# A change to a kernel

A Trainium2 kernel in raw Bass. Each change is traced through the code before it is run; then its result is given, and at the end why.

## The inputs

The reference program's inputs, by name, type and shape:

~~~text
L0_attn_x: float32 [2, 1024, 256]
L0_attn_W_K: float32 [16, 128, 256]
L0_attn_W_Q: float32 [16, 128, 256]
L0_attn_W_V: float32 [16, 128, 256]
L0_attn_W_O: float32 [256, 2048]
L0_ffn_router_weight: float32 [32, 256]
L0_ffn_e_score_correction_bias: float32 [32]
L0_ffn_gate_proj: float32 [32, 128, 256]
L0_ffn_up_proj: float32 [32, 128, 256]
L0_ffn_down_proj: float32 [32, 256, 128]
L0_ffn_shared_gate: float32 [256, 256]
L0_ffn_shared_up: float32 [256, 256]
L0_ffn_shared_down: float32 [256, 256]
~~~

## The kernel

This version passes the check below. Parts that the changes do not touch are left out, as marked.

~~~python
import concourse.bass as bass
import numpy as np
from concourse import mybir
from contextlib import ExitStack
F32 = mybir.dt.float32
F32R = mybir.dt.float32r
BF16 = mybir.dt.bfloat16
ALU = mybir.AluOpType
ACT = mybir.ActivationFunctionType
AX = mybir.AxisListType
P = 128
B, S, D = 2, 1024, 256
H, DH = 16, 128
E, I, SI = 32, 128, 256
G, TOPG, TOPK = 8, 4, 8
SCALE = 2.5
EPS = 1e-5
MASKED = 1.0e30
NEVER = -3.0e38
ND = D // P
NT = S // P
NQ = 512
NC = S // NQ
BC = NQ // P
PAIRS = H // 2
EX = E + SI // I
PAIR = """
# ... lines 28 to 32 left out
START = """
# ... lines 34 to 36 left out
MIDDLE = """
# ... lines 38 to 43 left out
ROUTE = """
# ... lines 45 to 50 left out
LAST = """
# ... lines 52 to 56 left out
def items(order):
    return [(w[0], *(int(i) for i in w[1:].split(".")), *([0] * ("." not in w))) for w in order.split()]
PROJ = [(1, "q", 0), (1, "k", 0), (1, "q", 1), (1, "k", 1),
        (0, "q", 0), (0, "k", 0), (0, "q", 1), (0, "k", 1)] + [(None, "v", n) for n in range(NT // 2)]
NX = len(PROJ)
X_OWN = 4
WARM = 52
ROWS = 2 * NT
TRS = 2 * (BC + NT)
BANKED = TRS + 2 * 2 * NC
NP = B * PAIRS
STATS, APPLY = 2 * BC + 1, BC + 4
TILES = 96
PT = TILES // 2
WORD = 16
BIG = 16384.0
GU = 2 * ND * I
RING, WC = 8, 2 * GU
PRE, WITH_PRE = 6, 5
PRE_LAST = EX - PRE * WITH_PRE
NEWTON = range(NC, B * NC + 2)
NS = B * NT
NTASK = NS + B * PT
LEAD, DEALT_BEHIND = 4, (26, 34, 42, 50)
NSH = SI // I
TAIL = 36
COMBINE = NT + PT + 6
LAST_ROUTED = NT + B * PT - 1
BY_DVE = 5
BY_PE = NT - BY_DVE
ADDS = NT * TOPK + BY_DVE * TOPK
YQ, XQ, GATHERS = 4, 4, 60
SCATTER_FROM, GATHER_FROM = 15, 15 + NT * TOPK // 2
def dealt():
    shared = [("s", 0, i) for i in range(NT)]
    result = shared[:LEAD]
    del shared[:LEAD]
    for u in range(B * PT):
        result.append(("m", *divmod(u, PT)))
        if u in DEALT_BEHIND:
            result.append(shared.pop(0))
    return result + shared + [("s", 1, i) for i in range(NT)]
TASKS = dealt()
def is_rows(g):
    return g < NTASK and TASKS[g][0] == "m"
def routed_at(u):
    return TASKS.index(("m", *divmod(u, PT)))
def step_items(n):
    result = [("A", n + 2, 0)] * (n + 2 < NTASK) + [("E", n + 4, 0)] * is_rows(n + 4)
    return result + [("B", n + 1, 0)] * (n + 1 < NTASK) + [("C", n, 0)]
# ... lines 107 to 120 left out
def tail_items():
    result, late = [], [("F", 1, k * NT + t) for k in range(TOPK) for t in range(BY_DVE)]
    for n in range(TAIL, NTASK):
        if n >= LAST_ROUTED:
            result += late[:BY_DVE]
            del late[:BY_DVE]
        result += step_items(n)
        if n >= COMBINE and 2 * (n - COMBINE) < NT * TOPK:
            result += [("F", 0, 2 * (n - COMBINE)), ("F", 0, 2 * (n - COMBINE) + 1)]
        if n > LAST_ROUTED:
            result += [("D", t, n - LAST_ROUTED - 1) for t in range(BY_DVE, NT)]
    return result + late + [("S", t, 0) for t in range(BY_DVE, NT)]
def woven(order, extra):
    result = list(order)
    for n, item in reversed(list(enumerate(extra))):
        result.insert((n + 1) * len(order) // (len(extra) + 1), item)
    return result
START, PAIR, MIDDLE = items(START), items(PAIR), items(MIDDLE)
ROUTE, LAST = items(ROUTE), items(LAST) + after_attention()
SLOTS = woven(PAIR, [("G", 0, n) for n in range(10)] + [("K", 0, 0), ("Q", 0, 0)])
DISPATCH = woven(PAIR, [("K", 0, n) for n in range(1, 7)] + [("J", 0, 0), ("Z", 0, 0)]
                 + [("K", 0, n) for n in range(7, 19)])
def flat(t):
    return t[:, :, :].rearrange("p a b -> p (a b)")
def walk(order):
    count = {"TW": 0, "V": 0, "XYLMQJZ": 0}
    for kind, k, n in order:
        group = next((g for g in count if kind in g), None)
        yield kind, k, n, count.get(group)
        if group:
            count[group] += 1
def count_of(order, what):
    return next(m for *item, m in walk(order) if tuple(item) == what)
def t_count(k, n):
    return [0, BC, BC + NT, 2 * BC + NT][k] + n
def uses(order):
    return sum(kind in "XYLMQJZ" for kind, _, _ in order)
def runs():
    result, x_before = [], uses(START)
    for first, end, order in [(0, PAIRS - 1, PAIR), (PAIRS - 1, PAIRS, MIDDLE), (PAIRS, PAIRS + 1, ROUTE),
                              (PAIRS + 1, PAIRS + 2, SLOTS), (PAIRS + 2, PAIRS + 3, DISPATCH),
                              (PAIRS + 3, NP - 1, PAIR),
                              (NP - 1, NP, LAST)]:
        result.append((first, end, order, x_before))
        x_before += (end - first) * uses(order)
    return result
RUNS = runs()
X_ROUTE, X_SLOTS, X_DISPATCH, X_LAST = RUNS[2][3], RUNS[3][3], RUNS[4][3], RUNS[-1][3]
def each_pair(engine, pair, unroll_from=NP, loop_to=NP):
    for first, end, order, x_before in RUNS:
        b = first // PAIRS
        if end - first == 1 or first >= unroll_from:
            for p in range(first, end):
                pair(b, p, order, (p - first) * NX + x_before)
        else:
            with engine.Fori(first, min(end, loop_to) if first < loop_to else end) as p:
                pair(b, p, order, (p - first) * NX + x_before)
            for p in range(loop_to, end) if first < loop_to else ():
                pair(b, p, order, (p - first) * NX + x_before)
def pow_count(q):
    return sum(5 if n in NEWTON else 1 for n in range(q))
def apply_count(q):
    return sum(BC if n in NEWTON else APPLY for n in range(q))
def norm_of(order, half):
    return half + B * NC if order in (ROUTE, LAST) else half
def gathered(i):
    return i % NT, i // NT
def scored(k):
    return ((k + 1) // 2) % 2, (k + 1) % 2, k == 3
def width(r):
    return P * (r + 1)
def first_column(r):
    return P if width(r) == NQ + P else 0
def key_cuts(r):
    cut = NQ - first_column(r)
    return [(0, min(cut, max(width(r), 2 * P)))] + [(cut, width(r))] * (width(r) > cut)
def layer(nc, x, w_a, w_b, w_o, router, bias, experts, out):
    with ExitStack() as ctx:
        build(nc, ctx, x, w_a, w_b, w_o, router, bias, experts, out)
def build(nc, ctx, x, w_a, w_b, w_o, router, bias, experts, out):
    def sb(name, shape, dt=F32, until=ctx):
        return until.enter_context(nc.sbuf_tensor(name, shape, dt))
    def sem(name):
        return ctx.enter_context(nc.semaphore("s_" + name))
    ws = nc.dram_tensor("ws", [EX, P, 2 * GU], F32, kind="Internal").ap()
    xs = [nc.dram_tensor(f"xs_{b}", [TILES * P, D], F32, kind="Internal").ap() for b in range(B)]
# ... lines 207 to 217 left out
    neg_max = sb("neg_max", [P, NT])
    row_sum, inv_sum = sb("row_sum", [P, NC, BC]), sb("inv_sum", [P, NC, BC])
    rw, bias_bc = sb("router_w", [P, ND, E]), sb("bias_bc", [P, E])
    rw_hi, rw_lo = sb("router_hi", [P, ND, E], F32R), sb("router_lo", [P, ND, E], F32R)
# ... lines 222 to 236 left out
    need = [sb(f"need{b}", [1, TOPK], mybir.dt.int32) for b in range(B)]
    owners = [sb(f"owners{b}", [1, TILES // WORD], mybir.dt.int32) for b in range(B)]
    bit, gain = sb("bit", [1, TILES]), sb("gain", [1, TILES])
    bits = sb("bits", [1, TILES // WORD])
    ends = [sb(f"ends{b}", [1, E], mybir.dt.int32) for b in range(B)]
    called = [sb(f"called{b}", [1, E], mybir.dt.int32) for b in range(B)]
    expT_b1, counts_b1 = raw_a[0:E, :], raw_b[:, 0:(NT + 1) * E]
    with ExitStack() as attention:
        prob = [sb(f"prob{c}", [P, BC, NQ * (c + 1)], F32, attention) for c in range(NC)]
        pT_hi = [sb(f"pT_hi{n}", [P, NQ], F32R, attention) for n in range(3)]
        pT_lo = [sb(f"pT_lo{n}", [P, NQ], F32R, attention) for n in range(3)]
        split_to = [sb(f"split_to{n}", [P, 2 * GU], F32R, attention) for n in range(2)]
        raw = [sb(f"raw{n}", [P, GU], F32, attention) for n in range(2)]
        sb("above_raw", [P, 1312], F32, attention)
        v_hi = [sb(f"v_hi{a}", [P, NT, DH], F32R, attention) for a in range(2)]
        v_lo = [sb(f"v_lo{a}", [P, NT, DH], F32R, attention) for a in range(2)]
        v_raw = sb("v_raw", [P, NT, DH], F32, attention)
        q_hi = [sb(f"q_hi{a}", [P, S], F32R, attention) for a in range(2)]
        q_lo = [sb(f"q_lo{a}", [P, S], F32R, attention) for a in range(2)]
        k_hi = [sb(f"k_hi{a}", [P, S], F32R, attention) for a in range(2)]
        k_lo = [sb(f"k_lo{a}", [P, S], F32R, attention) for a in range(2)]
        b_hi, b_lo = [sb(w, [P, 512], F32R, attention) for w in ("b_hi", "b_lo")]
        raw_o = sb("raw_o", [P, 2, D], F32, attention)
        o_hi = [sb(f"o_hi{a}", [P, D], F32R, attention) for a in range(2)]
        o_lo = [sb(f"o_lo{a}", [P, D], F32R, attention) for a in range(2)]
        pL_hi, pL_lo = [sb(w, [P, 2 * P], F32R, attention) for w in ("pL_hi", "pL_lo")]
        z_hi, z_lo = [sb(w, [P, NQ], F32R, attention) for w in ("z_hi", "z_lo")]
    with ExitStack() as routing:
        sb("below_split", [P, 6 * S + 6 * NQ], F32, routing)
        room_b0 = [sb(f"room{n}", [P, S], F32, routing) for n in range(3)]
        counts_b0 = sb("counts", [P, (NT + 1) * E], F32, routing)
        expT_b0 = sb("expT", [E, S], F32, routing)
    ring_cols = sb("ring", [P, RING * WC], F32R)
    above_ring = sb("above_ring", [P, 4 * D])
    shared_gu = [sb(f"shared_gu{n}", [P, 2 * GU], F32R)[:, :] for n in range(NSH)]
    shared_down = [sb(f"shared_down{n}", [P, D])[:, :] for n in range(NSH)]
    down_cols = sb("ring_down", [P, RING * D])
    ring_down = [down_cols[:, n * D:(n + 1) * D] for n in range(RING)]
    ring = [ring_cols[:, n * WC:(n + 1) * WC] for n in range(RING)]
    later = sb("later", [P, 4 * D])
    with ExitStack() as routing:
        room_b1 = [sb(f"late_room{n}", [P, S], F32, routing) for n in range(3)]
    yg = [sb(f"yg{n}", [P, D])[:, :] for n in range(24)]
    yg += [t[:, d, n * D:(n + 1) * D].bitcast(F32) for t in (xT_hi, xT_lo) for d in range(ND) for n in range(S // D)]
    yg += [t[:, n * D:(n + 1) * D] for t, count in ((later, 4), (above_ring, 4), (raw_a, 4)) for n in range(count)]
    yg += [xn[:, t, :] for t in range(NT)]
    xq = [sb(f"xq{n}", [P, 4, D])[:, :, :] for n in range(XQ)]
# ... lines 284 to 297 left out
    ps_s = [ctx.enter_context(nc.psum_tensor(f"ps_s{n}", [P, S], F32)) for n in range(2)]
    ps_t = [ctx.enter_context(nc.psum_tensor(f"ps_t{n}", [P, NQ], F32)) for n in range(2)]
    ps_z = ctx.enter_context(nc.psum_tensor("ps_z", [P, NQ], F32))
    ps_x = ctx.enter_context(nc.psum_tensor("ps_x", [P, NQ], F32))
    ps_gu = [ps_s[n][:, 0:NQ] for n in range(2)]
    ps_xT = [ps_s[n][:, NQ:] for n in range(2)]
    ps_hT = ps_t[0][:, 0:D]
    ps_sum = [bank[:, 0:D] for bank in (*ps_xT, ps_x)]
    ps_y = [ps_t[1][:, :], ps_z[:, :]]
    s_const, s_load = sem("const"), [sem(f"load{n}") for n in range(B * NT // 2)]
    s_in, s_router = sem("in"), sem("router")
    s_raw_a, s_raw_b = sem("raw_a"), sem("raw_b")
    s_raw_o = [sem(f"raw_o{a}") for a in range(2)]
    s_stats, s_pow, s_apply = sem("stats"), sem("pow"), sem("apply")
    s_a, s_b, s_v1 = sem("split_a"), sem("split_b"), sem("split_v1")
    s_o = [sem(f"split_o{a}") for a in range(2)]
    s_pool = sem("pool_hi")
    s_scores, s_row, s_max, s_exp = sem("scores"), sem("row"), sem("max"), sem("exp")
    s_bank, s_hi, s_bank_free = sem("bank"), sem("pT_hi"), sem("bank_free")
    s_pv = sem("pv")
    s_x, s_x_hi, s_x_free = sem("x"), sem("x_hi"), sem("x_free")
    s_z_hi, s_z_lo = sem("z_hi"), sem("z_lo")
    s_inv = sem("inv_sum")
    s_route, s_seen, s_slots, s_tables = sem("route"), sem("seen"), sem("slots"), sem("tables")
    s_zeroed, s_xs = sem("zeroed"), [sem(f"xs{b}") for b in range(B)]
    s_raw, s_pre = [sem(f"raw{n}") for n in range(2)], sem("pre_split")
    s_ws = [sem(f"ws{n}") for n in range(2)]
    s_ring, s_w = [sem(f"ring{n}") for n in range(RING)], sem("weights")
    s_xq, s_xT, s_xs_hi, s_xs_lo = [sem(f"xq{n}") for n in range(XQ)], sem("xT"), sem("xs_hi"), sem("xs_lo")
    s_gu, s_silu, s_h = sem("gu"), sem("silu"), sem("h")
    s_hT, s_hT_out = sem("hT"), sem("hT_out")
    s_y, s_y_out, s_y_add = sem("y"), sem("y_out"), sem("y_add")
    s_y_shared, s_shared = sem("y_shared"), sem("shared")
    s_ys = [sem(f"ys{n}") for n in range(YQ)]
    s_yg, s_acc = [sem(f"yg{n}") for n in range(GATHERS)], sem("acc")
    s_diagonal, s_sum = sem("diagonal"), sem("sum")
    s_need = sem("need")
    s_out = [sem(f"out{b}") for b in range(B)]
    MAX0, EXP0, BANK0, PV0, X0, O0 = 2, 2, 2, 3, 1, 1
    WS0, YS0 = 16, 16
    CONSTS = 23 + WORD
    X_SCORES = [X0 + x_before + count_of(order, ("M", b, 0)) + 1
                for b, (order, x_before) in enumerate([(ROUTE, X_ROUTE), (LAST, X_LAST)])]
    X_RANKS = [X0 + x_before + count_of(order, ("Q", b, 0)) + 1
               for b, (order, x_before) in enumerate([(SLOTS, X_SLOTS), (LAST, X_LAST)])]
    X_NEED = [X0 + x_before + count_of(order, ("Z", b, 0)) + 1
              for b, (order, x_before) in enumerate([(DISPATCH, X_DISPATCH), (LAST, X_LAST)])]
    X_TOKENS = X0 + X_LAST + count_of(LAST, ("Y", 2 * NC - 1, ND - 1)) + 1
    def done(g):
        what, b, i = TASKS[g]
        return (s_y, 2 * (b * PT + i) + 2) if what == "m" else (s_y_shared, b * NT + i + 1)
    def y_done(b, t):
        return b * TILES + t
    def load_x(engine, n):
        b, t = divmod(2 * n, NT)
        engine.dma_start(acc[:, 2 * n:2 * n + 2, :],
                         x[b, t * P:(t + 2) * P, :].rearrange("(t p) d -> p t d", p=P))\
            .then_inc(s_load[n], 16)
    block = ctx.enter_context(nc.Block())
    @block.sync
    def _(sp):
# ... lines 359 to 362 left out
        for n in range(2):
            sp.dma_start(raw[n][:, 0:GU], experts[n][:, 0:GU]).then_inc(s_raw[n], 16)
            sp.sem_inc(s_ws[n], WS0)
        sp.wait_ge(s_const, CONSTS)
        def store_split(e, p, k, last):
            sp.wait_ge(s_pre, p * PRE + k + 1)
            sp.dma_start(ws[e], split_to[k % 2][:, 0:2 * GU].bitcast(F32)).then_inc(s_ws[k % 2], 16)
            if not last:
                sp.dma_start(raw[k % 2][:, 0:GU], experts[e + 2][:, 0:GU]).then_inc(s_raw[k % 2], 16)
        def pair(p, now, then, count, fill):
            sp.wait_ge(s_a, 2 * (p + 1))
            if then is not None:
                sp.dma_start(raw_a[:, :], w_a[then]).then_inc(s_raw_a, 16)
            if count:
                store_split(p * PRE, p, 0, False)
            sp.wait_ge(s_o[1], p + O0)
            sp.dma_start(raw_o[:, 1, :], w_o[now * 2 + 1]).then_inc(s_raw_o[1], 16)
            for k in range(1, min(count, 3)):
                store_split(p * PRE + k, p, k, count < PRE and k >= count - 2)
            sp.wait_ge(s_b, p + 1)
            if then is not None:
# ... lines 384 to 401 left out
        def relay(b, place):
            sp.wait_ge(s_ring[place % RING if b == 0 else (-1 - place) % RING],
                       32 * (place // RING + (1 if b == 0 else E // RING)))
            sp.sem_inc(s_w, 1)
        def load(slot, which, wanted):
            sp.dma_start(ring[slot].bitcast(F32), ws[which], cond=wanted).then_inc(s_ring[slot], 16)
            sp.dma_start(ring_down[slot], experts[which][:, GU:], cond=wanted).then_inc(s_ring[slot], 16)
        def has_tokens(b, e):
            return sp.value_load(called[b][0:1, e:e + 1], min_val=0, max_val=1)
        def until_done(b, e):
            until = sp.value_load(ends[b][0:1, e:e + 1], min_val=0, max_val=TILES)
            sp.wait_ge(s_y, until + y_done(b, 0))
        sp.wait_ge(s_tables, 1)
        for n in range(NSH):
            sp.dma_start(shared_gu[n].bitcast(F32), ws[E + n]).then_inc(s_shared, 16)
            sp.dma_start(shared_down[n], experts[E + n][:, GU:]).then_inc(s_shared, 16)
        sp.wait_ge(s_pv, PV0 + NP * TRS)
        for e in range(E):
            wanted = has_tokens(0, e) if RING <= e < E - RING else None
# ... lines 421 to 446 left out
    def _(pool):
# ... lines 448 to 455 left out
        pool.affine_select(out=diagonal_keys, in_=diagonal_keys, compare_op=ALU.is_ge, fill=MASKED,
                           base=0, pattern=[[-1, P]], channel_multiplier=1).then_inc(s_const, 1)
        pool.sem_inc(s_o[1], O0)
        for signal in s_ys:
            pool.sem_inc(signal, YS0)
        def split(hi, lo, src, count, done):
            pool.tensor_tensor(hi, src, zero[:, 0:1].to_broadcast([P, src.shape[-1]]),
                               ALU.add).then_inc(s_pool, 1)
            pool.wait_ge(s_pool, count + 1)
            pool.tensor_tensor(lo, src, hi.bitcast(F32), ALU.subtract).then_inc(done, 1)
        def power(q):
            pool.wait_ge(s_stats, (q + 1) * STATS)
# ... lines 468 to 480 left out
            pool.tensor_tensor(scale[:, k, :], inv[:, k, :], tmp[:, k, :], ALU.mult).then_inc(s_pow, 1)
        def split_a(count):
            for part in range(2):
                at = slice(part * 512, (part + 1) * 512)
                split(a_hi[:, at], a_lo[:, at], raw_a[:, at], count + part, s_a)
        power(0)
        power(1)
        pool.wait_ge(s_apply, APPLY - BC)
        pool.wait_ge(s_raw_a, 16)
        split_a(0)
        pool.wait_ge(s_raw_b, 16)
        split(b_hi[:, :], b_lo[:, :], raw_b[:, :], 2, s_b)
        pool.wait_ge(s_raw_o[0], 16)
        split(o_hi[0][:, :], o_lo[0][:, :], raw_o[:, 0, :], 3, s_o[0])
        pool.wait_ge(s_in, 32)
        split(flat(rw_hi), flat(rw_lo), flat(rw), 4, s_router)
        pool.memset(pL_hi[:, 0:P].bitcast(F32), 0.0).then_inc(s_const, 1)
        pool.memset(pL_lo[:, 0:P].bitcast(F32), 0.0).then_inc(s_const, 1)
        pool.memset(flat(taken), 0.0).then_inc(s_const, 1)
        pool.memset(ones[:, :], 1.0).then_inc(s_const, 1)
        pool.memset(seen[:, 0, :], 0.0).then_inc(s_const, 1)
        pool.memset(tri[:, :], 1.0).then_inc(s_const, 1)
        pool.memset(below[:, :, :], 1.0).then_inc(s_const, 1)
        pool.memset(earlier[:, :, :], 1.0).then_inc(s_const, 1)
        pool.memset(gain[:, :], 0.0).then_inc(s_const, 1)
        for i in range(WORD):
            pool.memset(bit[:, :].rearrange("p (w i) -> p w i", i=WORD)[:, :, i],
                        float(2 ** (4 + i)) if i else 0.0).then_inc(s_const, 1)
        pool.iota(number_int, pattern=[[1, TILES]], base=0, channel_multiplier=0).then_inc(s_const, 1)
        pool.iota(thr_int, pattern=[[P, NT]], base=0, channel_multiplier=0).then_inc(s_const, 1)
        pool.wait_ge(s_const, 16 + 1 + WORD)
        pool.tensor_copy(number[:, :], number_int).then_inc(s_const, 1)
        pool.tensor_copy(thr[:, 1:], thr_int[:, 1:]).then_inc(s_const, 1)
        pool.memset(thr[:, 0:1], -1.0).then_inc(s_const, 1)
        pool.affine_select(out=tri[:, :], in_=tri[:, :], compare_op=ALU.is_gt, fill=0.0,
                           base=0, pattern=[[1, P]], channel_multiplier=-1).then_inc(s_const, 1)
        pool.affine_select(out=below[:, :, :], in_=below[:, :, :], compare_op=ALU.is_gt, fill=0.0,
                           base=0, pattern=[[1, E], [-1, E]], channel_multiplier=0).then_inc(s_const, 1)
        pool.affine_select(out=earlier[:, :, :], in_=earlier[:, :, :], compare_op=ALU.is_gt, fill=0.0,
                           base=0, pattern=[[1, G], [-1, G]], channel_multiplier=0).then_inc(s_const, 1)
        def split_v1(p, count, x_before):
            pool.wait_ge(s_x_free, x_before + X0)
            pool.wait_ge(s_pv, PV0 + p * TRS)
            split(flat(v_hi[1]), flat(v_lo[1]), flat(v_raw), count, s_v1)
        def split_o1(p, count):
            pool.wait_ge(s_raw_o[1], 16 * p + 16)
            pool.wait_ge(s_bank, p * BANKED + 1)
            split(o_hi[1][:, :], o_lo[1][:, :], raw_o[:, 1, :], count, s_o[1])
        def pre_split(p, k, count):
            pool.wait_ge(s_raw[k % 2], 16 * (PRE // 2 * p + k // 2) + 16)
            pool.wait_ge(s_ws[k % 2], 16 * (PRE // 2 * p + k // 2) + WS0)
            split(split_to[k % 2][:, 0:GU], split_to[k % 2][:, GU:2 * GU], raw[k % 2][:, 0:GU], count, s_pre)
        def scatter(b, i):
            t, k = divmod(i, TOPK)
            pool.indirect_dma_start(
                xs[b], bass.IndirectOffsetOnAxis(ap=slots[b][:, t, k:k + 1], axis=0),
                xn[:, t, :], None).then_inc(s_xs[b], 16)
        def paced_scatters(p, values, done):
            for n, v in enumerate(values):
                pool.wait_ge(s_pv, PV0 + p * TRS + v)
                scatter(0, (p - PAIRS - 3) * 16 + done + n)
        def pair(b, p, order, x_before):
# ... lines 543 to 579 left out
            pool.wait_ge(s_raw_o[0], 16 * p + 32)
            pool.wait_ge(s_pv, PV0 + p * TRS + t_count(2, 0) + 1)
            split(o_hi[0][:, :], o_lo[0][:, :], raw_o[:, 0, :], n + 1, s_o[0])
            n += 2
# ... lines 584 to 591 left out
        def behind_task(g):
            pool.wait_ge(*done(g))
        def gather(b, i):
            t, k = gathered(i)
            n = (b * NT * TOPK + i) % GATHERS
            pool.indirect_dma_start(
                yg[n], None, xs[b],
                bass.IndirectOffsetOnAxis(ap=slots[b][:, t, k:k + 1], axis=0)).then_inc(s_yg[n], 16)
# ... lines 600 to 620 left out
    def _(pe):
        pe.sem_inc(s_pv, PV0)
        pe.wait_ge(s_const, 6)
        for _ in range(WARM):
            pe.transpose(ps_t[0][:, 0:P], ident[:, :], ident[:, :])
        def three(to, w_hi, w_lo, m_hi, m_lo, start, stop, joins=False):
            pe.matmul(to, w_hi, m_hi, start=start, stop=False, skip_group_check=joins)
            pe.matmul(to, w_hi, m_lo, start=False, stop=False, skip_group_check=joins)
            return pe.matmul(to, w_lo, m_hi, start=False, stop=stop, skip_group_check=joins)
        def transpose_xn(q, d, bank):
            for t in range(BC):
                pe.wait_ge(s_apply, apply_count(q + 1) - BC + t + 1)
                last = pe.transpose(bank[:, t * P:(t + 1) * P],
                                    xn[:, q % NC * BC + t, d * P:(d + 1) * P], ident[:, :])
            last.then_inc(s_x, 1)
        def project(b, n, bank, weights):
            a, what, part = PROJ[n]
            if a == 1:
                pe.wait_ge(s_b, weights)
# ... lines 640 to 643 left out
            if what == "v":
                for j in range(2):
                    t = b * S + (2 * part + j) * P
                    for d in range(ND):
                        m = slice(512 + d * 2 * DH, 512 + (d + 1) * 2 * DH)
                        last = three(bank[:, j * 2 * DH:(j + 1) * 2 * DH],
                                     xT_hi[:, d, t:t + P], xT_lo[:, d, t:t + P],
                                     w_hi[:, m], w_lo[:, m], d == 0, d == ND - 1)
            else:
                at = 0 if what == "q" else ND * DH
                t = b * S + part * NQ
                for d in range(ND):
                    w = slice(at + d * DH, at + (d + 1) * DH)
                    last = three(bank[:, :], w_hi[:, w], w_lo[:, w], xT_hi[:, d, t:t + NQ],
                                 xT_lo[:, d, t:t + NQ], d == 0, d == ND - 1)
            last.then_inc(s_x, 1)
        def scores(a, r, row, x_need):
            pe.wait_ge(s_max, row + MAX0 - 1)
            pe.wait_ge(s_x_free, x_need + X0)
            q = slice(r * P, (r + 1) * P)
            for k0, k1 in key_cuts(r):
                to = ps_s[r % 2][:, first_column(r) + k0:first_column(r) + k1]
                last = three(to, q_hi[a][:, q], q_lo[a][:, q], k_hi[a][:, k0:k1],
                             k_lo[a][:, k0:k1], True, True)
            last.then_inc(s_scores, 1)
        def transpose(c, n, bank, use, rows):
            pe.wait_ge(s_bank_free, use + BANK0 - 1)
            pe.wait_ge(s_exp, rows + EXP0)
            for j in range(max(n - c * BC, 0), BC):
                last = pe.transpose(bank[:, j * P:(j + 1) * P], prob[c][:, j, n * P:(n + 1) * P],
                                    ident[:, :])
            last.then_inc(s_bank, 1)
        def times_v(a, c, n, t, t_use):
            pe.wait_ge(s_bank_free, t_use + BANK0 + 1)
            diag = max(n - c * BC, 0)
            if diag == BC - 1:
                m_hi, m_lo, q0 = pL_hi[:, :], pL_lo[:, :], (BC - 2) * P
            else:
                q0 = diag * P
                m_hi, m_lo = pT_hi[t % 3][:, q0:], pT_lo[t % 3][:, q0:]
            three(ps_z[:, q0:], v_hi[a][:, n, :], v_lo[a][:, n, :], m_hi, m_lo, n == 0,
                  n == (c + 1) * BC - 1).then_inc(s_pv, 1)
        def project_out(a, n, bank, use, chunk, weights):
            pe.wait_ge(s_bank_free, use + BANK0 - 1)
            pe.wait_ge(s_z_lo, chunk)
            pe.wait_ge(s_o[a], weights)
            for j in range(2):
                q = slice((2 * n + j) * P, (2 * n + j + 1) * P)
                last = three(bank[:, j * D:(j + 1) * D], z_hi[:, q], z_lo[:, q],
                             o_hi[a][:, :], o_lo[a][:, :], True, True)
            last.then_inc(s_bank, 1)
        def attend(kind, k, n, m, p, order, x_before):
            a, c = k // 2, k % 2
            if kind == "R":
                na, c_, is_next = scored(k)
                r = c_ * BC + n
                scores(na, r, (p + 1) * ROWS + r if is_next else p * ROWS + na * NT + r,
                       x_before - 2 if k == 0 else
                       x_before + count_of(order, ("X", 2 * k - 1, 0)) + 1)
            elif kind == "T":
                transpose(c, n, ps_t[m % 2], p * BANKED + m, p * ROWS + a * NT + (c + 1) * BC)
            elif kind == "V":
                if a == 1 and n == 0:
                    pe.wait_ge(s_v1, p + 1)
                times_v(a, c, n, m, p * BANKED + count_of(order, ("T", k, n)))
            elif kind == "W":
                project_out(a, n, ps_t[m % 2], p * BANKED + m, p * 4 + k + 1,
                            p + 1 if a == 0 else p + 1 + O0)
        def logits(b, c, to):
            at = slice(b * S + c * NQ, b * S + (c + 1) * NQ)
            for d in range(ND):
                last = three(to[0:E, :], rw_hi[:, d, :], rw_lo[:, d, :], xT_hi[:, d, at],
                             xT_lo[:, d, at], d == 0, d == ND - 1)
            last.then_inc(s_x, 1)
        def transpose_scores(to, b):
            for t in range(NT):
                last = pe.transpose(to[:, t * E:(t + 1) * E], expT[b][:, t * P:(t + 1) * P],
                                    ident[0:E, 0:E])
            last.then_inc(s_x, 1)
        def count_ranks(b):
            pe.wait_ge(s_seen, b + 1)
            pe.matmul(ps_x[:, 0:NT * E], ones[:, :], seen[:, 0:NT, :].rearrange("p t e -> p (t e)"),
                      start=True, stop=False)
            pe.matmul(ps_x[:, 0:NT * E], tri[:, :], flat(chosen), start=False, stop=True)
            pe.matmul(ps_x[:, NT * E:(NT + 1) * E], ones[:, :], seen[:, NT, :],
                      start=True, stop=True).then_inc(s_x, 1)
        def turn(to, t, rows):
            pe.transpose(to, t, ident[0:rows, 0:rows]).then_inc(s_x, 1)
        weights, downs, at_tile = {}, {}, {}
        def expert(b, j):
            w, n = divmod(j, WORD)
            if n == 0:
                word = pe.value_load(owners[b][0:1, w:w + 1], min_val=0, max_val=2 ** (WORD + 4) - 1)
                at_tile["word"], at_tile["expert"] = word, pe.snap(word & (E - 1))
            else:
                at_tile["expert"] = pe.snap(at_tile["expert"] + (at_tile["growth"] & 1), min_val=0,
                                            max_val=E - 1)
            at_tile["growth"] = at_tile["word"] >> (5 + n)
            return at_tile["expert"]
# ... lines 743 to 772 left out
        def transpose_rows(g):
            _, b, i = TASKS[g]
            u = b * PT + i
            if u % 2 == 0:
                pe.wait_ge(s_xq[u // 2 % XQ], 16 * (u // 2 // XQ) + 16)
            for j in range(2):
                for d in range(ND):
                    at = (j * ND + d) * P
                    last = pe.transpose(ps_xT[u % 2][:, at:at + P],
                                        xq[u // 2 % XQ][:, u % 2 * 2 + j, d * P:(d + 1) * P], ident[:, :])
            last.then_inc(s_xT, 1)
        def transpose_h(g):
            if g == 0:
                pe.wait_ge(s_bank_free, BANK0 + NP * BANKED)
            else:
                pe.wait_ge(s_hT_out, g)
            pe.wait_ge(s_h, g + 1)
            for j in range(2):
                last = pe.transpose(ps_hT[:, j * I:(j + 1) * I], h[g % 2][:, j * I:(j + 1) * I], ident[:, :])
            last.then_inc(s_hT, 1)
        def down(g):
# ... lines 794 to 796 left out
            if g == 0:
                pe.wait_ge(s_bank_free, BANK0 + NP * BANKED)
            elif g == 1:
                pe.wait_ge(s_z_lo, NP * 4)
# ... lines 801 to 814 left out
        def moe(kind, g):
            if kind == "A":
                gate_up(g)
            elif kind == "B":
                transpose_h(g)
            elif kind == "C":
                down(g)
            elif kind == "E":
                transpose_rows(g)
        for kind, k, n, m in walk(START):
# ... lines 825 to 833 left out
            elif kind == "R":
                scores(0, n, n, count_of(START, ("X", X_OWN + 1, 0)) + 1)
        pe.wait_ge(s_const, CONSTS)
        pe.wait_ge(s_router, 1)
        def pair(b, p, order, x_before):
# ... lines 839 to 864 left out
        def add_gathered(t, k):
            j, i = k * BY_PE + t - BY_DVE, NT * TOPK + k * NT + t
            if j == 0:
                pe.wait_ge(s_xs_lo, B * PT)
            pe.wait_ge(s_diagonal, j + 1)
            pe.wait_ge(s_yg[i % GATHERS], 16 * (i // GATHERS) + 16)
            pe.matmul(ps_sum[t - BY_DVE], diagonal[:, j % 8, :], yg[i % GATHERS], start=k == 0,
                      stop=k == TOPK - 1).then_inc(s_sum, 1)
# ... lines 873 to 878 left out
    def _(act):
        load_x(act, 1)
        act.dma_start(raw_a[:, :], w_a[0]).then_inc(s_raw_a, 16)
        act.dma_start(raw_b[:, :], w_b[0]).then_inc(s_raw_b, 16)
        act.dma_start(raw_o[:, 0, :], w_o[0]).then_inc(s_raw_o[0], 16)
        act.sem_inc(s_exp, EXP0)
        def xn_high(half, d, bank, use):
            act.wait_ge(s_x, use + 1)
            act.activation(xT_hi[:, d, half * NQ:(half + 1) * NQ], bank[:, :],
                           ACT.Copy).then_inc(s_x_hi, 1)
        def project(n, bank, use):
            a, what, part = PROJ[n]
            act.wait_ge(s_x, use + 1)
            if what == "v":
                src = bank[:, :].rearrange("p (t a h) -> p a t h", t=2, a=2)
                t = slice(2 * part, 2 * part + 2)
                act.activation(v_raw[:, t, :], src[:, 1], ACT.Copy)
                act.activation(v_hi[0][:, t, :], src[:, 0], ACT.Copy).then_inc(s_x_hi, 1)
            elif what == "q":
                act.activation(q_hi[a][:, part * NQ:(part + 1) * NQ], bank[:, :], ACT.Copy,
                               scale=-DH ** -0.5).then_inc(s_x_hi, 1)
            else:
                act.activation(k_hi[a][:, part * NQ:(part + 1) * NQ], bank[:, :],
                               ACT.Copy).then_inc(s_x_hi, 1)
        def exponentials(r, row):
            act.wait_ge(s_max, row + MAX0 + 1)
            c, j = r // BC, r % BC
            to = prob[c][:, j, 0:width(r)]
            act.activation(to, to, ACT.Exp, scale=-1.0, bias=neg_max[:, r:r + 1],
                           accum_out=row_sum[:, c, j:j + 1]).then_inc(s_exp, 1)
        def attend(kind, k, n, m, p):
            c = k % 2
            if kind == "R":
                na, c_, is_next = scored(k)
                r = c_ * BC + n
                exponentials(r, (p + 1) * ROWS + r if is_next else p * ROWS + na * NT + r)
            elif kind == "T":
                t = t_count(k, n)
                act.wait_ge(s_bank, p * BANKED + m + 1)
                act.wait_ge(s_pv, p * TRS + t + PV0 - 2)
                j = max(n - c * BC, 0)
                to = pL_hi[:, P:] if j == BC - 1 else pT_hi[t % 3][:, j * P:]
                act.activation(to, ps_t[m % 2][:, j * P:], ACT.Copy).then_inc(s_hi, 1)
            elif kind == "V" and n == (c + 1) * BC - 1:
                act.wait_ge(s_pv, p * TRS + m + PV0 + 1)
                act.activation(z_hi[:, :], ps_z[:, :], ACT.Copy).then_inc(s_z_hi, 1)
        def load_rows(q):
            b, i = divmod(q, PT // 2)
            if i == 0:
                act.wait_ge(s_xs[b], 16 * NT * TOPK)
            act.dma_start(xq[q % XQ], xs[b][i * NQ:(i + 1) * NQ, :].rearrange("(t p) d -> p t d", p=P))\
                .then_inc(s_xq[q % XQ], 16)
        def rows_due(u):
            q = u // 2 + XQ
            if u % 2 == 0 or q >= B * PT // 2 or PT // 2 <= q < PT // 2 + XQ - 2:
                return []
            return range(PT // 2, q + 1) if q == PT // 2 + XQ - 2 else [q]
        def store_rows(q):
            b, i = divmod(q, PT // 2)
            act.wait_ge(s_y_out, 2 * q + 2)
            act.dma_start(xs[b][i * NQ:(i + 1) * NQ, :].rearrange("(t p) d -> p t d", p=P),
                          yq[q % YQ].rearrange("p (t d) -> p t d", d=D)).then_inc(s_ys[q % YQ], 16)
        def moe(kind, g):
# ... lines 942 to 951 left out
            elif kind == "B":
                act.wait_ge(s_hT, g + 1)
                if g >= 2:
                    act.wait_ge(*done(g - 2))
                act.activation(hT[g % 2], ps_hT, ACT.Copy).then_inc(s_hT_out, 1)
                if g >= 2 and g - 2 != LAST_ROUTED and is_rows(g - 2) and TASKS[g - 2][2] % 2:
                    store_rows((TASKS[g - 2][1] * PT + TASKS[g - 2][2]) // 2)
            elif kind == "C" and what == "m":
# ... lines 960 to 963 left out
                act.activation(yq[q % YQ][:, u % 2 * NQ:(u % 2 + 1) * NQ], ps_y[g % 2],
                               ACT.Copy).then_inc(s_y_out, 1)
                if g == LAST_ROUTED:
                    store_rows(u // 2)
            elif kind == "E":
                act.wait_ge(s_xT, u + 1)
                act.wait_ge(s_gu, 1 if u < 2 else routed_at(u - 2) + 1)
                act.activation(xs_hi[u % 2], ps_xT[u % 2], ACT.Copy).then_inc(s_xs_hi, 1)
                for q in rows_due(u):
                    load_rows(q)
# ... lines 974 to 981 left out
        def pair(_, p, order, x_before):
            for kind, k, n, m in walk(order):
# ... lines 984 to 987 left out
                elif kind == "L":
                    act.wait_ge(s_x, x_before + m + 1)
                    act.activation(expT[k][:, n * NQ:(n + 1) * NQ], ps_x[0:E, :], ACT.Exp,
                                   scale=-1.0).then_inc(s_x_hi, 1)
                elif kind == "M":
                    act.wait_ge(s_x, x_before + m + 1)
                    act.activation(flat(score), ps_x[:, 0:NT * E], ACT.Copy).then_inc(s_x_hi, 1)
                elif kind == "Q":
                    act.wait_ge(s_x, x_before + m + 1)
                    act.activation(counts[k], ps_x[:, 0:(NT + 1) * E], ACT.Copy).then_inc(s_x_hi, 1)
                elif kind == "J":
                    act.wait_ge(s_x, x_before + m + 1)
                    act.activation(worst_by[k], ps_x[0:NT * TOPK, 0:P], ACT.Copy).then_inc(s_x_hi, 1)
                elif kind == "Z":
                    act.wait_ge(s_x, x_before + m + 1)
                    act.activation(worst_row[k], ps_x[0:1, 0:NT * TOPK], ACT.Copy).then_inc(s_x_hi, 1)
                elif kind in "ABCE":
                    moe(kind, k)
# ... lines 1006 to 1018 left out
    def _(dve):
# ... lines 1020 to 1022 left out
        def norm(q, stage):
            k, tile = q % 2, q % (B * NC) * BC
            if stage < 2 and q < B * NC:
                dve.wait_ge(s_load[2 * q + stage], 16)
            if stage < 2:
# ... lines 1028 to 1052 left out
                                      ALU.mult).then_inc(s_apply, 1)
                    dve.wait_ge(s_apply, own + 4)
            for t in range(2 * stage - 4, 2 * stage - 2):
                dve.tensor_scalar(xn[:, q % NC * BC + t, :], acc[:, tile + t, :], mv[:, k, t, 0:1],
                                  scale[:, k, t:t + 1], ALU.subtract, ALU.mult).then_inc(s_apply, 1)
        def xn_low(half, d, bank, use):
            at = slice(half * NQ, (half + 1) * NQ)
            dve.wait_ge(s_x_hi, use + 1)
            dve.tensor_tensor(xT_lo[:, d, at], bank[:, :], xT_hi[:, d, at].bitcast(F32),
                              ALU.subtract).then_inc(s_x_free, 1)
        def project(n, bank, use):
            a, what, part = PROJ[n]
            dve.wait_ge(s_x_hi, use + 1)
            if what == "v":
                src = bank[:, :].rearrange("p (t a h) -> p a t h", t=2, a=2)
                t = slice(2 * part, 2 * part + 2)
                dve.tensor_tensor(v_lo[0][:, t, :], src[:, 0], v_hi[0][:, t, :].bitcast(F32),
                                  ALU.subtract).then_inc(s_x_free, 1)
            elif what == "q":
                at = slice(part * NQ, (part + 1) * NQ)
                dve.scalar_tensor_tensor(q_lo[a][:, at], bank[:, :], -DH ** -0.5,
                                         q_hi[a][:, at].bitcast(F32), ALU.mult,
                                         ALU.subtract).then_inc(s_x_free, 1)
            else:
                at = slice(part * NQ, (part + 1) * NQ)
                dve.tensor_tensor(k_lo[a][:, at], bank[:, :], k_hi[a][:, at].bitcast(F32),
                                  ALU.subtract).then_inc(s_x_free, 1)
        def maximum(r, row):
            dve.wait_ge(s_scores, row + 1)
            dve.sem_inc(s_row, 1)
            first = first_column(r)
            dve.tensor_tensor_reduce(prob[r // BC][:, r % BC, 0:width(r)],
                                     ps_s[r % 2][:, first:first + width(r)],
                                     later_keys[:, S - width(r):], 1.0, -NEVER, ALU.add, ALU.min,
                                     neg_max[:, r:r + 1]).then_inc(s_max, 1)
        def attend(kind, k, n, m, b, p):
            a, c = k // 2, k % 2
            if kind == "R":
                na, c_, is_next = scored(k)
                r = c_ * BC + n
                maximum(r, (p + 1) * ROWS + r if is_next else p * ROWS + na * NT + r)
            elif kind == "T":
                t = t_count(k, n)
                j = max(n - c * BC, 0)
                hi = pL_hi[:, P:] if j == BC - 1 else pT_hi[t % 3][:, j * P:]
                lo = pL_lo[:, P:] if j == BC - 1 else pT_lo[t % 3][:, j * P:]
                dve.wait_ge(s_hi, p * TRS + t + 1)
                dve.tensor_tensor(lo, ps_t[m % 2][:, j * P:], hi.bitcast(F32),
                                  ALU.subtract).then_inc(s_bank_free, 1)
                if n == 0:
                    dve.reciprocal(inv_sum[:, c, :], row_sum[:, c, :]).then_inc(s_inv, 1)
            elif kind == "V" and n == (c + 1) * BC - 1:
                dve.wait_ge(s_z_hi, p * 4 + k + 1)
                dve.tensor_tensor(z_lo[:, :], ps_z[:, :], z_hi[:, :].bitcast(F32),
                                  ALU.subtract).then_inc(s_z_lo, 1)
            elif kind == "W":
                dve.wait_ge(s_bank, p * BANKED + m + 1)
                dve.wait_ge(s_inv, p * 4 + k + 1)
                for j in range(2):
                    q = 2 * n + j
                    to = acc[:, b * NT + c * BC + q, :]
                    last = dve.scalar_tensor_tensor(
                        to, ps_t[m % 2][:, j * D:(j + 1) * D], inv_sum[:, c, q:q + 1],
                        to, ALU.mult, ALU.add)
                last.then_inc(s_bank_free, 1)
        routed = 0
        def step(*instructions):
            nonlocal routed
            for instruction in instructions:
                instruction.then_inc(s_route, 1)
            routed += len(instructions)
        def ready():
            dve.wait_ge(s_route, routed)
        m4 = biased[:, :, :].rearrange("p t (g k) -> p t g k", k=E // G)
        def route(b, stage):
# ... lines 1128 to 1133 left out
            elif stage == 1:
                step(dve.tensor_tensor(pair_a[:, :, :], m4[:, :, :, 0], m4[:, :, :, 1], ALU.max),
                     dve.tensor_tensor(pair_b[:, :, :], m4[:, :, :, 2], m4[:, :, :, 3], ALU.max))
                ready()
                step(dve.tensor_tensor(group[:, :, :], pair_a[:, :, :], pair_b[:, :, :], ALU.add))
# ... lines 1139 to 1141 left out
            elif stage == 2:
                step(dve.tensor_tensor(group[:, :, :], group[:, :, :], pair_a[:, :, :], ALU.max))
                ready()
                step(dve.tensor_tensor(group[:, :, :], group[:, :, :], pair_b[:, :, :], ALU.max))
# ... lines 1146 to 1264 left out
        written = {}
        def last_write(b, t, signal, count):
            if (b, t) in written:
                dve.wait_ge(*written[b, t])
            written[b, t] = signal, count
        def moe(kind, g):
# ... lines 1271 to 1280 left out
            elif kind == "C" and what == "s":
                if g == 0:
                    dve.wait_ge(s_bank_free, BANK0 + NP * BANKED)
                dve.wait_ge(*done(g))
                last_write(b, i, s_y_add, b * NT + i + 1)
# ... lines 1286 to 1291 left out
        def combine(b, i):
            t, k = gathered(i)
            at = b * NT * TOPK + i
            dve.wait_ge(s_yg[at % GATHERS], 16 * (at // GATHERS) + 16)
            last_write(b, t, s_acc, at + 1 if b == 0 else NT * TOPK + k * BY_DVE + t + 1)
            to = acc[:, b * NT + t, :]
            dve.scalar_tensor_tensor(to, yg[at % GATHERS], ck[b][:, t, k:k + 1], to,
                                     ALU.mult, ALU.add).then_inc(s_acc, 1)
# ... lines 1300 to 1310 left out
        dve.wait_ge(s_in, 32)
        dve.wait_ge(s_const, CONSTS)
        def pair(b, p, order, x_before):
            for kind, k, n, m in walk(order):
                if kind == "N":
                    if n == 0 and order is LAST and k >= NC:
                        use = count_of(order, ("W", k, 1)) + 1
                        dve.wait_ge(s_bank_free, BANK0 + p * BANKED + use)
                    if n == 2 and order is LAST and k == NC:
                        dve.wait_ge(s_xs[0], 16 * NT * TOPK)
# ... lines 1321 to 1325 left out
                elif kind == "L":
                    dve.wait_ge(s_x_hi, x_before + m + 1)
                    part = expT[k][:, n * NQ:(n + 1) * NQ]
                    dve.tensor_scalar(part, part, 1.0, None, ALU.add).then_inc(s_x_free, 1)
                elif kind == "M":
                    dve.wait_ge(s_x_hi, x_before + m + 1)
                    dve.reciprocal(flat(score), flat(score)).then_inc(s_x_free, 1)
                elif kind == "G":
                    route(k, n)
                elif kind == "K":
                    dispatch(k, n)
                elif kind == "Q":
                    dve.wait_ge(s_x_hi, x_before + m + 1)
                    dve.tensor_tensor(rooms[k][0][:, 0:E * NT].rearrange("p (e j) -> p e j", j=NT),
                                      counts[k][:, NT * E:].unsqueeze(2).to_broadcast([P, E, NT]),
                                      thr[:, :].unsqueeze(1).to_broadcast([P, E, NT]),
                                      ALU.is_gt).then_inc(s_x_free, 1)
                elif kind == "J":
                    dve.wait_ge(s_x_hi, x_before + m + 1)
                    dve.tensor_reduce(worst[k], worst_by[k], AX.X, ALU.min).then_inc(s_x_free, 1)
                elif kind == "Z":
                    dve.wait_ge(s_x_hi, x_before + m + 1)
                    step(dve.tensor_reduce(worst_of[k], worst_row[k].rearrange("p (t k) -> p k t", k=TOPK),
                                           AX.X, ALU.min))
# ... lines 1350 to 1367 left out
def kernel(**inputs):
    import concourse.bacc as bacc
    from concourse.bass_utils import run_bass_kernel_spmd
    def by_chunk(w):
        w = np.swapaxes(w, -1, -2)
        w = w.reshape(*w.shape[:-2], ND, P, w.shape[-1])
        return np.swapaxes(w, -3, -2)
# ... lines 1375 to 1380 left out
    def shared(w):
        return w.reshape(SI // I, I, D)
# ... lines 1383 to 1398 left out
    args = [nc.dram_tensor(k, v.shape, mybir.dt.from_np(v.dtype), kind="ExternalInput").ap()
            for k, v in arrays.items()]
    out = nc.dram_tensor("out_dram", (B, S, D), F32, kind="ExternalOutput").ap()
# ... lines 1402 to 1405 left out
~~~

## The check

Each version is built for the chip and then run in the instruction-level simulator with its race detector on. The run must end, and the outputs must be finite and agree with the reference within bounds. A version can fail by a data race, a semaphore race, a deadlock, NaN or inf, wrong values, a read of memory that it has not written, or a refusal by the build. The simulator fills memory that was never written with NaN and refuses most reads of bytes that still belong to an earlier tile.

## Change 1, to the kernel above

~~~diff
--- before.py
+++ after.py
@@ -259,7 +259,7 @@
         raw_o = sb("raw_o", [P, 2, D], F32, attention)
         o_hi = [sb(f"o_hi{a}", [P, D], F32R, attention) for a in range(2)]
         o_lo = [sb(f"o_lo{a}", [P, D], F32R, attention) for a in range(2)]
-        pL_hi, pL_lo = [sb(w, [P, 2 * P], F32R, attention) for w in ("pL_hi", "pL_lo")]
+        pL, v_last = sb("pL", [P, P], F32, attention), sb("v_last", [P, 2, DH], F32, attention)
         z_hi, z_lo = [sb(w, [P, NQ], F32R, attention) for w in ("z_hi", "z_lo")]
     with ExitStack() as routing:
         sb("below_split", [P, 6 * S + 6 * NQ], F32, routing)
@@ -335,7 +335,7 @@
     s_out = [sem(f"out{b}") for b in range(B)]
     MAX0, EXP0, BANK0, PV0, X0, O0 = 2, 2, 2, 3, 1, 1
     WS0, YS0 = 16, 16
-    CONSTS = 23 + WORD
+    CONSTS = 21 + WORD
     X_SCORES = [X0 + x_before + count_of(order, ("M", b, 0)) + 1
                 for b, (order, x_before) in enumerate([(ROUTE, X_ROUTE), (LAST, X_LAST)])]
     X_RANKS = [X0 + x_before + count_of(order, ("Q", b, 0)) + 1
@@ -494,8 +494,6 @@
         split(o_hi[0][:, :], o_lo[0][:, :], raw_o[:, 0, :], 3, s_o[0])
         pool.wait_ge(s_in, 32)
         split(flat(rw_hi), flat(rw_lo), flat(rw), 4, s_router)
-        pool.memset(pL_hi[:, 0:P].bitcast(F32), 0.0).then_inc(s_const, 1)
-        pool.memset(pL_lo[:, 0:P].bitcast(F32), 0.0).then_inc(s_const, 1)
         pool.memset(flat(taken), 0.0).then_inc(s_const, 1)
         pool.memset(ones[:, :], 1.0).then_inc(s_const, 1)
         pool.memset(seen[:, 0, :], 0.0).then_inc(s_const, 1)
@@ -508,7 +506,7 @@
                         float(2 ** (4 + i)) if i else 0.0).then_inc(s_const, 1)
         pool.iota(number_int, pattern=[[1, TILES]], base=0, channel_multiplier=0).then_inc(s_const, 1)
         pool.iota(thr_int, pattern=[[P, NT]], base=0, channel_multiplier=0).then_inc(s_const, 1)
-        pool.wait_ge(s_const, 16 + 1 + WORD)
+        pool.wait_ge(s_const, 14 + 1 + WORD)
         pool.tensor_copy(number[:, :], number_int).then_inc(s_const, 1)
         pool.tensor_copy(thr[:, 1:], thr_int[:, 1:]).then_inc(s_const, 1)
         pool.memset(thr[:, 0:1], -1.0).then_inc(s_const, 1)
@@ -521,7 +519,8 @@
         def split_v1(p, count, x_before):
             pool.wait_ge(s_x_free, x_before + X0)
             pool.wait_ge(s_pv, PV0 + p * TRS)
-            split(flat(v_hi[1]), flat(v_lo[1]), flat(v_raw), count, s_v1)
+            whole = slice(0, (NT - 1) * DH)
+            split(flat(v_hi[1])[:, whole], flat(v_lo[1])[:, whole], flat(v_raw)[:, whole], count, s_v1)
         def split_o1(p, count):
             pool.wait_ge(s_raw_o[1], 16 * p + 16)
             pool.wait_ge(s_bank, p * BANKED + 1)
@@ -676,13 +675,13 @@
         def times_v(a, c, n, t, t_use):
             pe.wait_ge(s_bank_free, t_use + BANK0 + 1)
             diag = max(n - c * BC, 0)
+            q0 = diag * P
             if diag == BC - 1:
-                m_hi, m_lo, q0 = pL_hi[:, :], pL_lo[:, :], (BC - 2) * P
+                whole = v_last[:, c, :] if a == 0 else v_raw[:, n, :]
+                pe.matmul(ps_z[:, q0:], whole, pL[:, :], start=False, stop=True).then_inc(s_pv, 1)
             else:
-                q0 = diag * P
-                m_hi, m_lo = pT_hi[t % 3][:, q0:], pT_lo[t % 3][:, q0:]
-            three(ps_z[:, q0:], v_hi[a][:, n, :], v_lo[a][:, n, :], m_hi, m_lo, n == 0,
-                  n == (c + 1) * BC - 1).then_inc(s_pv, 1)
+                three(ps_z[:, q0:], v_hi[a][:, n, :], v_lo[a][:, n, :], pT_hi[t % 3][:, q0:],
+                      pT_lo[t % 3][:, q0:], n == 0, False).then_inc(s_pv, 1)
         def project_out(a, n, bank, use, chunk, weights):
             pe.wait_ge(s_bank_free, use + BANK0 - 1)
             pe.wait_ge(s_z_lo, chunk)
@@ -893,7 +892,11 @@
                 src = bank[:, :].rearrange("p (t a h) -> p a t h", t=2, a=2)
                 t = slice(2 * part, 2 * part + 2)
                 act.activation(v_raw[:, t, :], src[:, 1], ACT.Copy)
-                act.activation(v_hi[0][:, t, :], src[:, 0], ACT.Copy).then_inc(s_x_hi, 1)
+                if part % 2:
+                    act.activation(v_last[:, part // 2, :], src[:, 0, 1], ACT.Copy)
+                split = 2 * part + 2 - (part == NT // 2 - 1)
+                act.activation(v_hi[0][:, 2 * part:split, :], src[:, 0, 0:split - 2 * part],
+                               ACT.Copy).then_inc(s_x_hi, 1)
             elif what == "q":
                 act.activation(q_hi[a][:, part * NQ:(part + 1) * NQ], bank[:, :], ACT.Copy,
                                scale=-DH ** -0.5).then_inc(s_x_hi, 1)
@@ -917,7 +920,7 @@
                 act.wait_ge(s_bank, p * BANKED + m + 1)
                 act.wait_ge(s_pv, p * TRS + t + PV0 - 2)
                 j = max(n - c * BC, 0)
-                to = pL_hi[:, P:] if j == BC - 1 else pT_hi[t % 3][:, j * P:]
+                to = pL[:, :] if j == BC - 1 else pT_hi[t % 3][:, j * P:]
                 act.activation(to, ps_t[m % 2][:, j * P:], ACT.Copy).then_inc(s_hi, 1)
             elif kind == "V" and n == (c + 1) * BC - 1:
                 act.wait_ge(s_pv, p * TRS + m + PV0 + 1)
@@ -1065,8 +1068,9 @@
             dve.wait_ge(s_x_hi, use + 1)
             if what == "v":
                 src = bank[:, :].rearrange("p (t a h) -> p a t h", t=2, a=2)
-                t = slice(2 * part, 2 * part + 2)
-                dve.tensor_tensor(v_lo[0][:, t, :], src[:, 0], v_hi[0][:, t, :].bitcast(F32),
+                n = 2 - (part == NT // 2 - 1)
+                t = slice(2 * part, 2 * part + n)
+                dve.tensor_tensor(v_lo[0][:, t, :], src[:, 0, 0:n], v_hi[0][:, t, :].bitcast(F32),
                                   ALU.subtract).then_inc(s_x_free, 1)
             elif what == "q":
                 at = slice(part * NQ, (part + 1) * NQ)
@@ -1094,9 +1098,11 @@
             elif kind == "T":
                 t = t_count(k, n)
                 j = max(n - c * BC, 0)
-                hi = pL_hi[:, P:] if j == BC - 1 else pT_hi[t % 3][:, j * P:]
-                lo = pL_lo[:, P:] if j == BC - 1 else pT_lo[t % 3][:, j * P:]
                 dve.wait_ge(s_hi, p * TRS + t + 1)
+                if j == BC - 1:
+                    dve.sem_inc(s_bank_free, 1)
+                    return
+                hi, lo = pT_hi[t % 3][:, j * P:], pT_lo[t % 3][:, j * P:]
                 dve.tensor_tensor(lo, ps_t[m % 2][:, j * P:], hi.bitcast(F32),
                                   ALU.subtract).then_inc(s_bank_free, 1)
                 if n == 0:
~~~

### Trace

1. The hunks, in order.
- Allocation: `pL_hi`, `pL_lo` ([P,256] F32R) give way to `pL` [P,128] F32 and `v_last` [P,2,128] F32.
- `CONSTS` goes from 39 to 37.
- Two `pL` memsets go, with two increments of `s_const`.
- The Pool wait on `s_const` goes from 33 to 31.
- `split_v1` splits v tiles 0..6 only.
- `times_v`: at `diag == 3`, one F32 matmul into `ps_z[:, 384:]` from `v_last` (a=0) or `v_raw[:, n, :]` (a=1) and `pL`; the others use `three(..., n == 0, False)`.
- ACT `project`: a new copy into `v_last`; `v_hi[0]` skips tile 7.
- ACT "T": the last diagonal block goes to `pL`.
- DVE `project`: `v_lo[0]` skips tile 7.
- DVE "T": at `j == 3`, `dve.sem_inc(s_bank_free, 1)` and `return`.

2. `s_const`. Two increments leave and both constants fall by 2. Between the split of `rw` and the wait stand 7 memsets, 16 `bit` memsets and 2 iotas, 25 increments; 31 − 25 = 6 come earlier, matching `pe.wait_ge(s_const, 6)`. Six follow the wait: 31 + 6 = 37 = `CONSTS`. The removed block carried no waits. The counts agree.

3. Space. The old pair took 2048 bytes a partition, the new 512 + 1024 = 1536. Only `z_hi`, `z_lo` follow and move by 512 bytes. They lie far above the routing rooms, which start behind `below_split` (9216 words) and are short. The later tensors allocated over them (in the left-out lines) may pair differently; their first-write waits are partly left out.

4. Who writes what is read. NT = 8, BC = 4, `part` runs 0..3. Part 1 writes `v_last[:, 0]` from `src[:, 0, 1]`, tile 3; part 3 writes `v_last[:, 1]`, tile 7. `diag == 3` occurs at (c=0, n=3) and (c=1, n=7), so `v_last[:, c]` is the right tile. `split` is 2, 4, 6, 7, so `v_hi[0]` covers tiles 0..6; the DVE `n` is 2, 2, 2, 1, the same range. `three` reads n = 0..2 at c=0 and n = 0..6 at c=1, so tile 3 is still split and tile 7 of `v_hi`/`v_lo` is never read. `whole` is 896 columns, tiles 0..6. No unwritten bytes are read.

5. The matmul. Operands are `whole` [128,128] and `pL` [128,128], both F32 in SBUF, output 128 columns of `ps_z`. `add_gathered` already runs F32 operands, and the old zero half only added zeros to columns 256..383. `start=True` at n=0 writes columns 0..511 and sets their written-bits, so `start=False` at columns 384..511 accumulates. The group ends with `stop=True` on a narrower slice than it began with, as it did before with `q0 = 256`. Values hold.

6. DVE early return. `if n == 0` needs j = 0, so the `reciprocal` and `s_inv` are never skipped. `s_bank_free` still gains one per T. The `sem_inc` runs on the sequencer. The Trainium skill, "PSUM — Partial Sum Buffer", states that a sequencer instruction waits only for earlier instructions to be dispatched, not completed. Can this increment land before the increment of the previous T's `tensor_tensor`? At k=0: T n=2 writes `pT_lo[2]` after `s_hi >= p*TRS + 3`; T n=3 does `wait_ge(s_hi, p*TRS + 4)` then the `sem_inc`. By itself the wait covers ACT's copy into `pL`, not the DVE subtract. ACT's copy for n=3 waits on `s_bank` and on `s_pv >= p*TRS + 3 + 3 − 2`, which is V n=0. The transpose for n=3 waits `s_bank_free >= use + 1`, with use = p*BANKED + m, which counts up to T n=1. Neither covers the subtract of n=2. Then `times_v` for n=2 waits `s_bank_free >= t_use + 3`, the count meant to be completed by the subtract of n=2; the `sem_inc` of n=3 can complete it instead, provided transpose n=3 is issued before V n=2 and no R step, for which ACT waits on `s_max`, stands between the two T steps. The order strings are left out, but three `pT` slots and two banks exist for such a lead. The wait can then be met by either increment, and PE reads `pT_lo[2]` unordered with its writer. The existing `dve.sem_inc(s_row, 1)` does not settle this: no printed line waits on `s_row`, and it has a single kind of incrementer. If V n=2 is issued before transpose n=3 on PE, the wait has passed first and this closes.

7. `pL` write after read. `pL_hi[:, P:]` had the same writer and reader: ACT waits `s_pv >= p*TRS + t + 1`, which covers V t−3; the previous reader is t=3 for t=11, t=11 for t=15. Covered. Read after write runs ACT `s_hi`, DVE wait, `s_bank_free`, PE wait, subject to step 6.

8. `v_last`. Its copy has no increment of its own but precedes the `v_hi[0]` copy that raises `s_x_hi`, like `v_raw`, which Pool reads through `s_x_free`. It is written and read at the same points as `v_hi[0]`, so the same chains cover it.

9. `v_raw` gains a PE reader, at k=2 n=3 (t=15) and k=3 n=7 (t=23, the last V of the pair). Before, only Pool read it, at the start of the pair: `split_v1` waits `s_x_free >= x_before + X0` and `s_pv >= PV0 + p*TRS`. The v projections for pair p+1 run inside pair p, since that wait counts them in `x_before`. They overwrite `v_hi[0]`, so they follow the V steps of k=1, and they overwrite `v_raw` in the same item. Does ACT's `act.activation(v_raw[:, t, :], src[:, 1], ACT.Copy)` for part 1 come after V t=15, and part 3 after V t=23? Its only wait is `s_x >= use + 1`. If the projection matmuls are issued after the V on PE, matmuls complete in order and this wait covers the read. If issued before, V reads the values of pair p+1, wrong in any case. The new v values are first needed at V k=0 of the next pair, so the projections may sit late; part 1 after t=15 is plausible, part 3 after t=23 less sure. The PAIR string is left out, and the change leaves it untouched, so the printed lines cannot close this. Read after write is closed by `pe.wait_ge(s_v1, p + 1)`.

10. Weighing. Counts, shapes, coverage and the accumulation close. Two faults stay open. The one in step 6 lies in printed lines: `s_bank_free` now has a sequencer increment that nothing orders behind the engine increment before it, and it is met at pair 0, t=3, ahead of any a=1 step. The `v_raw` reuse of step 9 comes later (t=15 or 23) and depends on the left-out order. The first should show as a wait on `s_bank_free` that two increments can meet, with a data race on `pT_lo` the second most likely label. The forecast is a semaphore race.

Verdict before the run: it fails with a semaphore race (chance of passing: 24 in 100).

### Result

The version failed with a semaphore race.

~~~text
SemaphoreRace: PE (I-4620) waits for semaphore $130 s_bank_free >= 15, which can be met by DVE (I-21821) (incremented it to 15) and also by DVE (I-21825) (incremented it to 16): on hardware the wait may pass after either.
~~~

## Trying a fix

Step 6 found this: `dve.sem_inc(s_bank_free, 1)` can overtake the preceding DVE increment. In the message, I-21821 makes 15 and I-21825 makes 16, while PE wants 15. With `BANK0` that puts uses 12 and 13 in pair 0. The repair tried here waits for all earlier increments.

~~~diff
--- before.py
+++ after.py
@@ -1101,4 +1101,5 @@
                 dve.wait_ge(s_hi, p * TRS + t + 1)
                 if j == BC - 1:
+                    dve.wait_ge(s_bank_free, BANK0 + p * BANKED + m)
                     dve.sem_inc(s_bank_free, 1)
                     return
~~~

Before use `m` of pair `p`, `s_bank_free` has received `BANK0 + p * BANKED + m`, so the new wait asks only for earlier DVE releases and cannot pass early. The sequencer increment then follows the increment that PE counts. No total changes and no deadlock is expected. The open risk is step 9: `v_raw` may be overwritten before its new PE reader, depending on the left-out order. A pass is the likelier outcome. Chance of passing: 76 in 100.

The patched version passed the check.

The pass confirms that the added wait orders this increment behind those before it; the patched version was not run on a chip. The patch cures the fault and keeps the whole change. Its price is a wait: VectorE's sequencer now stands until its earlier releases have completed. Putting the increment back on the `tensor_tensor` of this block would order it too, as in the original kernel, but would bring back an instruction that the change removed. The `v_raw` doubt in the forecast rested on left-out order and did not show.

## Why change 1 failed

The Trainium skill, "PSUM — Partial Sum Buffer", decides the case: the sequencer only waits for prior instructions to be dispatched, not to complete, so with no wait for them between, the increment of a bare `sem_inc` can land while VectorE's earlier engine instruction, with its own increment, is still in flight. In the original kernel it rode on the `tensor_tensor` of the same block, behind the earlier ones in VectorE's FIFO queue. By the skill's rule a chip is exposed too (not run): if the two increments are those of t=10 and t=11, PE could read `pT_lo[1]` unfinished.

The trace in hindsight. Step 6 decided it, with the right line and rule. Step 10 placed it at "pair 0, t=3", where that wait would be 2 + 2 + 1 = 5; the message names 15, likely t=10 against t=11. Step 6 had made the t=3 case conditional on the left-out order strings and did not run k=1. The `v_raw` reuse of step 9 also rested on the left-out `PAIR` string; the patched version keeps `v_raw[:, n, :]` unchanged and passes, so that doubt is settled for the simulator. Step 3 rested on left-out waits and step 8 on likeness to `v_hi[0]`; the same pass bears both out.

To carry over. When a change replaces an instruction's `.then_inc` by a bare `sem_inc` on a counting semaphore, check, at every trip that takes the branch, that the increment is ordered behind the completion of the engine instruction that supplies the previous count, or behind every wait that is meant to be met without it. Either order is enough for the waits that are meant to be met without it; with neither, the wait here could pass early.
